# A change to a kernel

A Trainium2 kernel in raw Bass. Each change is traced through the code before it is run; then its result is given, and at the end why.

## The inputs

The reference program's inputs, by name, type and shape:

~~~text
L0_attn_x: float32 [4, 512, 256]
L0_attn_Wqkv: float32 [256, 768]
L0_attn_bqkv: float32 [768]
L0_attn_Wout: float32 [256, 256]
L0_attn_bout: float32 [256]
L0_ffn_gate_w: float32 [8, 256]
L0_ffn_gate_b: float32 [8]
L0_ffn_w1: float32 [8, 512, 256]
L0_ffn_b1: float32 [8, 512]
L0_ffn_w2: float32 [8, 256, 256]
L0_ffn_b2: float32 [8, 256]
L1_attn_Wq: float32 [256, 256]
L1_attn_bq: float32 [256]
L1_attn_Wk: float32 [128, 256]
L1_attn_bk: float32 [128]
L1_attn_Wv: float32 [128, 256]
L1_attn_bv: float32 [128]
L1_attn_Wo: float32 [256, 256]
L1_attn_bo: float32 [256]
L1_attn_rand_matrix: float32 [8, 16]
L1_ffn_W1: float32 [1024, 256]
L1_ffn_W2: float32 [256, 1024]
L1_ffn_W3: float32 [1024, 256]
~~~

## The kernel

This version passes the check below. Parts that the changes do not touch are left out, as marked.

~~~python
from contextlib import ExitStack
import numpy as np
import concourse.bass as bass
from concourse import mybir
ALU = mybir.AluOpType
ACT = mybir.ActivationFunctionType
F32 = mybir.dt.float32
F32R = mybir.dt.float32r
U32 = mybir.dt.uint32
I32 = mybir.dt.int32
AX_X = mybir.AxisListType.X
P = 128
BATCH, SEQ, D = 4, 512, 256
TOKENS = BATCH * SEQ
TILES = TOKENS // P
BATCH_P = P // BATCH
BT = SEQ // P
KC = D // P
EPS = 1e-5
E, I = 8, 256
IC = I // P
HID = 1024
HC = HID // P
H, HD = 16, 16
HALF = HD // 2
HKV = 8
MASK = -10000.0
SK = 64
NB = 2 * -(-((2 * TOKENS + E * (P - 1)) // P) // 2)
PAIRS = NB // 2
REAL = 2 * TOKENS
LO_ROW = 32
ROUND_P = 1.5 * 2.0 ** 23 * P
REC_W1 = KC * 2 * I
REC_W2 = IC * D
REC = REC_W1 + REC_W2 + 2 * IC
def f32(ap):
    return ap.bitcast(F32)
# ... lines 39 to 50 left out
class Norm:
    def __init__(self, nc, sem, g, tag, slots):
        self.nc, self.g, self.slots = nc, g, slots
# ... lines 54 to 74 left out
    def rstd(self, pool, b):
        nc, g, q = self.nc, self.g, self.slot(b)
        pool.wait_ge(self.var_done, b + 1)
        nc.gpsimd.tensor_tensor(g.var_eps[:, q, :], g.bn2[:, q, :, 1], g.eps[:, 0:BT], ALU.add) \
            .then_inc(self.eps_done, 1)
        pool.wait_ge(self.eps_done, b + 1)
        nc.gpsimd.tensor_tensor(g.rstd[:, q, :], g.var_eps[:, q, :], g.neg_half[:, 0:BT], ALU.pow) \
            .then_inc(self.rstd_done, 1)
    def normalise(self, dve, b, x_block):
        nc, g, q = self.nc, self.g, self.slot(b)
        dve.wait_ge(self.rstd_done, b + 1)
        if not isinstance(b, int) or b >= self.slots:
            dve.wait_ge(self.turned, b - self.slots + 1)
# ... lines 88 to 91 left out
    def turn(self, pe, b, banks):
        nc, g, q = self.nc, self.g, self.slot(b)
        pe.wait_ge(self.xn_done, b + 1)
        if not isinstance(b, int) or b >= self.slots:
            pe.wait_ge(self.lo_done, b - self.slots + 1)
        for k in range(KC):
            for i in range(BT):
                last = nc.tensor.transpose(g.ps[:, banks + k, i * P:(i + 1) * P],
                                           g.xn[:, q, i, k * P:(k + 1) * P], g.ident[:, :])
        last.then_inc(self.turned, 1)
    def high(self, act, b, banks, xt_hi):
        act.wait_ge(self.turned, b + 1)
        self.nc.scalar.activation(xt_hi, self.g.ps[:, banks:banks + KC, :], ACT.Copy) \
            .then_inc(self.hi_done, 1)
    def low(self, dve, b, banks, xt_hi, xt_lo):
        dve.wait_ge(self.hi_done, b + 1)
        self.nc.vector.tensor_tensor(xt_lo, self.g.ps[:, banks:banks + KC, :], f32(xt_hi),
                                     ALU.subtract).then_inc(self.lo_done, 1)
def program(nc, ins, out):
    with ExitStack() as ctx:
        sb = lambda n, shape, dt=F32: ctx.enter_context(nc.sbuf_tensor(n, shape, dt))
        sem = lambda n: ctx.enter_context(nc.semaphore(n))
        g = Shared()
        g.ps = ctx.enter_context(nc.psum_tensor("ps", [P, 8, 512], F32))
        g.x = sb("x", [P, TILES, D])
        g.turned_dram = [nc.dram_tensor(f"x_turned{n}", (TOKENS, D), F32, kind="Internal").ap() for n in range(2)]
        g.ident = sb("ident", [P, P])
# ... lines 119 to 123 left out
        g.rstd = sb("rstd", [P, BATCH, BT])
        g.ones = sb("ones", [P, P], F32R)
        g.strict = sb("strict", [P, P], F32R)
        g.column = sb("column", [P, P])
        g.ahead = sb("ahead", [P, P])
        g.blocks = sb("blocks", [P, NB])
        g.token = sb("token", [P, 2 * TILES])
# ... lines 131 to 134 left out
        g.minus_low = sb("minus_low", [P, 1])
# ... lines 136 to 147 left out
        ahead = lambda n, q, shape: nc.alloc_sbuf_tensor_at(f"{n}{q % 2}", shape, F32R, offset=nc.sbuf_top - (q + 1) * one)
# ... lines 149 to 151 left out
        ctx.enter_context(nc.sbuf_tensor("w_space", [P, one], F32, side="right"))
# ... lines 153 to 156 left out
        hadamard_stage(nc, g, ins, 1, out, sem("stored"))
# ... lines 158 to 165 left out
class Region:
    def __init__(self, nc, ctx, name, size):
# ... lines 168 to 170 left out
        ctx.enter_context(nc.sbuf_tensor(name, [P, size // 4], F32))
# ... lines 172 to 178 left out
def constants(nc, pool, g, done):
# ... lines 180 to 189 left out
    nc.gpsimd.iota(g.ahead[:, :], [[1, P]], base=0, channel_multiplier=-1, **exact).then_inc(done, 1)
    pool.wait_ge(done, 1)
    nc.gpsimd.tensor_scalar(g.strict[:, :], g.ahead[:, :], 0.0, None, ALU.is_gt)
    nc.gpsimd.tensor_scalar(g.minus_low[:, :], g.row[:, :], float(LO_ROW), -1.0, ALU.is_ge, ALU.mult).then_inc(done, 1)
    pool.wait_ge(done, 2)
    nc.gpsimd.tensor_scalar(g.row_e[:, :], g.minus_low[:, :], float(LO_ROW), None, ALU.mult).then_inc(done, 1)
    pool.wait_ge(done, 3)
    nc.gpsimd.tensor_tensor(g.row_e[:, :], g.row_e[:, :], g.row[:, :], ALU.add).then_inc(done, 1)
def experts_stage(nc, g, ins, which, x_dram):
    with ExitStack() as ctx:
        tag = f"moe{which}"
        sb = lambda n, shape, dt=F32: ctx.enter_context(nc.sbuf_tensor(f"{tag}_{n}", shape, dt))
# ... lines 202 to 208 stand in the diff
        top = sb("top", [P, TILES, 8])
        top_at = sb("top_at", [P, TILES, 8], U32)
        top_atf = sb("top_atf", [P, TILES, 2])
        margin = sb("margin", [P, TILES])
        route = sb("route", [P, 2, TILES])
        chosen = sb("chosen", [P, TILES, E], F32R)
        count = sb("count", [P, 4, E])
        pos = sb("pos", [P, 3, 2 * TILES])
        index = sb("index", [P, 2, NB], U32)
        owner = sb("owner", [P, NB])
        owner_i = sb("owner_i", [P, NB], I32)
        owner_row = sb("owner_row", [P, NB], F32R)
        b1_row = sb("b1_row", [P, 2 * IC * P], F32R)
        b2_row = sb("b2_row", [P, D], F32R)
        xs = sb("xs", [P, 2, 2, D])
# ... lines 224 to 230 stand in the diff
        b2_hi = units("b2_hi", [P, D], F32R)
        units.again()
        sig = units("sig", [P, 2, IC, P])
        y = units("y", [P, 2, 2, IC, P])
        yb = [units(f"yb{q}", [P, 2, 2, IC, P], F32R) for q in range(2)]
        made = units("made", [P, 2, 2, D])
        had_r = units("had_r", [P, 2, P], F32R)
        if which == 1:
            w3_raw = sb("w3_raw", [P, KC, HID])
# ... lines 240 to 242 left out
        slot_row = wide("slot_row", [P, 2 * TILES, P], F32R)
        wide.again()
        part = [wide(f"part{q}", [P, HC, D], F32R) for q in range(2)]
        narrow = Region(nc, ctx, f"{tag}_narrow", 16384)
# ... lines 247 to 253 stand in the diff
        slot_token = narrow("slot_token", [P, 2 * TILES, NB], F32R)
        index_f = narrow("index_f", [P, 6, NB])
        narrow.again()
        xb = [narrow(f"xb{q}", [P, 2, 2, KC, P], F32R) for q in range(2)]
        gated = narrow("gated", [P, 2, 2, IC, P])
# ... lines 259 to 267 stand in the diff
            sem("ranked"), sem("spread"), sem("tokens_ps"), sem("index_done"), sem("owner_done"))
        b1_turned, b_hi, b_row = sem("b1_turned"), sem("b_hi"), sem("b_row")
        xn_stored = sem("xn_stored")
        gathered = [sem(f"gathered{s}") for s in range(2)]
# ... lines 272 to 276 left out
        combined = sem("combined")
        norm = Norm(nc, sem, g, "norm", BATCH)
        split = lambda t, name: [(t[0][:, k, :], t[1][:, k, :], ins[name][:, k, :]) for k in range(KC)]
        flat = lambda ap: ap.rearrange("p a n -> p (a n)")
# ... lines 281 to 293 left out
        Y_BANK, O_BANK = g.ps[:, 6, :], g.ps[:, 7, :]
# ... lines 295 to 297 left out
        def _(sp):
            if which == 0:
                for b in range(BATCH):
                    sp.dma_start(g.x[:, b * BT:(b + 1) * BT, :], x_dram[:, b * BT:(b + 1) * BT, :]) \
                        .then_inc(x_here[b], 16)
                    if b == 0:
                        sp.dma_start(g.ident[:, :], ins["ident"]).then_inc(consts, 16)
            sp.dma_start(gate_w[:, :, :], ins["gate_w"]).then_inc(small_here, 16)
            sp.dma_start(gate_b[:, :], ins["gate_b"].rearrange("(a e) -> a e", a=1).partition_broadcast(P)) \
                .then_inc(small_here, 16)
            sp.dma_start(iota[:, :], ins["iota"]).then_inc(small_here, 16)
# ... lines 309 to 328 stand in the diff
                    sp.wait_ge(later_lo, j)
                sp.dma_start(later[:, 0:hi.shape[1]], source).then_inc(later_here, 16)
            if which == 1:
                sp.dma_start(w3_raw[:, :, :], ins["w3"]).then_inc(w3_here, 16)
            for s in range(2):
# ... lines 334 to 340 stand in the diff
        @block.gpsimd
        def _(pool):
            if which == 0:
                constants(nc, pool, g, pool_const)
# ... lines 345 to 366 stand in the diff
            def gather(j):
                if j >= 2:
                    pool.wait_ge(x_turned, j - 1)
                for i in range(2):
# ... lines 371 to 385 left out
        @block.tensor
        def _(pe):
            if which == 0:
                pe.wait_ge(consts, 16)
# ... lines 390 to 427 stand in the diff
                return nc.tensor.value_load(owner_i[0:1, n:n + 1], min_val=0, max_val=E - 1)
            def turn(j):
                pe.wait_ge(gathered[j % 2], 32 * (j // 2 + 1))
                for i in range(2):
                    for k in range(KC):
                        last = nc.tensor.transpose(x_bank(j)[:, (i * KC + k) * P:(i * KC + k + 1) * P],
                                                   xs[:, j % 2, i, k * P:(k + 1) * P], g.ident[:, :])
                last.then_inc(x_turned, 1)
            def first(j):
                mine = [expert(2 * j + i) for i in range(2)]
# ... lines 438 to 459 left out
            def second(j):
                mine = [expert(2 * j + i) for i in range(2)]
# ... lines 462 to 484 left out
            if which == 1:
                pe.wait_ge(later_lo, len(jobs))
                pe.wait_ge(y_done, PAIRS)
                for o in range(HC):
                    for q in range(2):
                        for i in range(HC):
                            odd = bin(o & i).count("1") % 2
                            last = nc.tensor.matmul(g.ps[:, o // 2, (o % 2) * D:(o % 2 + 1) * D], had_r[:, odd, :],
                                                    part[q][:, i, :], start=(q == 0 and i == 0),
                                                    stop=(q == 1 and i == HC - 1))
                last.then_inc(mixed, 1)
# ... lines 496 to 516 stand in the diff
                    act.wait_ge(h_ready, j - 1)
                nc.scalar.activation(xb[0][:, j % 2, :, :, :], x_bank(j), ACT.Copy).then_inc(xhi_done, 1)
            def sigmoid(j):
                act.wait_ge(h_ready, j + 1)
                if j:
                    act.wait_ge(gate_done, j)
                nc.scalar.activation(sig[:, :, :, :], h_part(j, 0), ACT.Sigmoid, scale=1.702).then_inc(sig_done, 1)
            def high_y(j):
# ... lines 525 to 527 left out
                nc.scalar.activation(yb[0][:, j % 2, :, :, :], Y_BANK, ACT.Copy).then_inc(yhi_done, 1)
            def out(j):
# ... lines 530 to 532 left out
                nc.scalar.activation(made[:, j % 2, :, :], O_BANK, ACT.Copy).then_inc(out_done, 1)
            def high_later(j):
                act.wait_ge(later_here, 16 * (j + 1))
                hi = jobs[j][0]
                nc.scalar.activation(hi, later[:, 0:hi.shape[1]], ACT.Copy).then_inc(later_hi, 1)
# ... lines 538 to 549 left out
            if which == 1:
# ... lines 551 to 553 left out
                nc.scalar.activation(g.w3[0][:, :, :], w3_raw[:, :, :], ACT.Copy).then_inc(w3_hi, 1)
                act.wait_ge(mixed, 1)
                nc.scalar.activation(flat(g.w2[0][:, :, :]), flat(g.ps[:, 0:4, :]), ACT.Copy, scale=HID ** -0.5) \
                    .then_inc(w2_hi, 1)
        @block.vector
        def _(dve):
            def low(b):
                norm.low(dve, b, 4 + 2 * (b % 2), xt[0][:, b % 2, :, :], xt[1][:, b % 2, :, :])
            def stats(b):
# ... lines 563 to 568 stand in the diff
                    stats(b + 1)
                norm.normalise(dve, b, x_block(b))
                if b:
# ... lines 572 to 676 stand in the diff
                                        f32(xb[0][:, j % 2, :, :, :]).rearrange("p i k s -> p (i k s)"),
                                        ALU.subtract).then_inc(xlo_done, 1)
            def gate(j):
# ... lines 680 to 682 left out
                nc.vector.tensor_tensor(gated[:, j % 2, :, :, :], h_part(j, 0), sig[:, :, :, :], ALU.mult) \
                    .then_inc(gate_done, 1)
            def product(j):
# ... lines 686 to 688 left out
                nc.vector.scalar_tensor_tensor(out=y[:, j % 2, :, :, :], in0=h_part(j, 1), scalar=1.0,
                                               in1=gated[:, j % 2, :, :, :], op0=ALU.add, op1=ALU.mult).then_inc(y_done, 1)
            def low_y(j):
                dve.wait_ge(yhi_done, j + 1)
                nc.vector.tensor_tensor(yb[1][:, j % 2, :, :, :].rearrange("p i c s -> p (i c s)"), Y_BANK,
                                        f32(yb[0][:, j % 2, :, :, :]).rearrange("p i c s -> p (i c s)"),
                                        ALU.subtract).then_inc(ylo_done, 1)
            def low_later(j):
                dve.wait_ge(later_hi, j + 1)
                hi, lo, _ = jobs[j]
                nc.vector.tensor_tensor(lo, later[:, 0:hi.shape[1]], f32(hi), ALU.subtract).then_inc(later_lo, 1)
            low_x(0)
            for j in range(PAIRS + 2):
# ... lines 702 to 704 left out
                    gate(j)
                    product(j)
                if 1 <= j <= PAIRS:
# ... lines 708 to 713 stand in the diff
            for b in range(BATCH):
                if which == 1 and b == 2:
                    dve.wait_ge(w2_hi, 1)
                    nc.vector.scalar_tensor_tensor(
# ... lines 718 to 726 stand in the diff
                            out=g.x[:, t, :], in0=back[:, b % 2, r, i, :], scalar=route[:, r, t:t + 1],
                            in1=g.x[:, t, :], op0=ALU.mult, op1=ALU.add)
                    last.then_inc(combined, 1)
def attention_stage(nc, g, ins):
    with ExitStack() as ctx:
        sb = lambda n, shape, dt=F32: ctx.enter_context(nc.sbuf_tensor(f"att_{n}", shape, dt))
        sem = Semaphores(nc, ctx, "att")
        xn = sb("xn", [P, BT, D])
        xt = [sb(f"xt{q}", [P, KC, SEQ], F32R) for q in range(2)]
        ct = [sb(f"ct{q}", [P, KC, SEQ], F32R) for q in range(2)]
        b_row = sb("b_row", [P, 3 * D], F32R)
# ... lines 738 to 752 left out
        b_hi = early("b_hi", [P, 3 * D], F32R)
# ... lines 754 to 758 left out
        consts, zeroed, ready, cleared = sem("consts"), sem("zeroed"), sem("ready"), sem("cleared")
# ... lines 760 to 772 left out
        norm = Norm(nc, sem, g, "norm", BATCH)
# ... lines 774 to 783 left out
        def _(sp):
            row = lambda ap: ap.rearrange("(a n) -> a n", a=1)
            sp.dma_start(rope_c[:, :, :], ins["rope_c"]).then_inc(consts, 16)
            sp.dma_start(rope_s[:, :, :], ins["rope_s"]).then_inc(consts, 16)
            sp.dma_start(mask[:, :], ins["mask"]).then_inc(consts, 16)
            sp.dma_start(bout[:, :], row(ins["bout"]).partition_broadcast(P)).then_inc(consts, 16)
            sp.wait_ge(zeroed, 1)
            for r in (0, LO_ROW):
                sp.dma_start(b_src[r:r + 1, :], row(ins["bqkv"])).then_inc(consts, 16)
# ... lines 793 to 802 left out
        def _(pool):
# ... lines 804 to 810 left out
            pool.wait_ge(consts, CONSTS)
# ... lines 812 to 828 left out
            def low(n):
                pool.wait_ge(hi_done, n + 1)
                b, i = n // BT, n % BT
                halves = rot[:, n % 2, :].rearrange("p (s h d) -> p s h d", s=2, d=HD)
                for s, (stack, hi, lo) in enumerate(((q_stack, 0, 1), (k_stack, 0, 2))):
                    last = nc.gpsimd.tensor_tensor(stack[:, b % 2, i, :, lo * HD:(lo + 1) * HD], halves[:, s, :, :],
                                                   f32(stack[:, b % 2, i, :, hi * HD:(hi + 1) * HD]), ALU.subtract)
                last.then_inc(lo_done, 1)
# ... lines 837 to 878 left out
        def _(pe):
# ... lines 880 to 885 left out
            def project(b, i, bank, cols, done):
                out = g.ps[:, bank, 0:cols.stop - cols.start]
                nc.tensor.matmul(out, g.ones[:, :], b_row[:, cols], start=True, stop=False)
                steps = [(k, a, c) for k in range(KC) for a, c in ((0, 0), (0, 1), (1, 0))]
# ... lines 890 to 899 left out
            def turn_stack(w, stack, bank, done):
                b, hp = w // PAIR, w % PAIR
                for i in range(BT):
                    flat = f32(stack[:, b % 2, i, :, :]).rearrange("p h c -> p (h c)")
# ... lines 904 to 975 left out
            def project_half(b, half, bank):
                pe.wait_ge(clo_done, 2 * b + 2)
                steps = [(k, a, c) for k in range(KC) for a, c in ((0, 0), (0, 1), (1, 0))]
# ... lines 979 to 1096 left out
        def _(act):
            def high_x(b, k, bank):
# ... lines 1099 to 1101 left out
                nc.scalar.activation(xt[0][:, k, :], g.ps[:, bank, :], ACT.Copy).then_inc(xhi_done, 1)
            def out_qk(b, i, bank):
# ... lines 1104 to 1108 left out
                nc.scalar.activation(qk[:, n % 2, :], g.ps[:, bank, :], ACT.Copy).then_inc(qk_out, 1)
            def out_v(b, i, bank):
# ... lines 1111 to 1113 left out
                nc.scalar.activation(v[:, b % 2, i, :, 0:HD], g.ps[:, bank, 0:D].rearrange("p (h d) -> p h d", d=HD),
                                     ACT.Copy).then_inc(v_out, 1)
            def high(b, i):
                n = 4 * b + i
                act.wait_ge(rot_done, n + 1)
                if b >= 2:
                    act.wait_ge(q2_ps, PAIR * (b - 1))
                halves = rot[:, n % 2, :].rearrange("p (s h d) -> p s h d", s=2, d=HD)
                cols = lambda stack: stack[:, b % 2, i, :, :].rearrange("p h (c d) -> p h c d", d=HD)
                twice = lambda s: halves[:, s, :, :].unsqueeze(2).to_broadcast([P, H, 2, HD])
                nc.scalar.activation(cols(q_stack)[:, :, 0:3:2, :], twice(0), ACT.Copy)
                nc.scalar.activation(cols(k_stack)[:, :, 0:2, :], twice(1), ACT.Copy).then_inc(hi_done, 1)
# ... lines 1126 to 1135 left out
            def exponentials(t):
# ... lines 1137 to 1141 left out
                for a in range(2):
                    act.wait_ge(st_ps, 2 * t + a + 1)
                    nc.scalar.activation(probs[:, w % 3, a, at:at + n], g.ps[:, 2 + a, 0:n], ACT.Exp,
                                         scale=HD ** -0.5).then_inc(exp_done, 1)
# ... lines 1146 to 1214 left out
        def _(dve):
# ... lines 1216 to 1274 left out
            def add(b, half, bank):
# ... lines 1276 to 1353 left out
def hadamard_stage(nc, g, ins, which, out, stored):
    with ExitStack() as ctx:
        tag = f"had{which}"
        sb = lambda n, shape, dt=F32: ctx.enter_context(nc.sbuf_tensor(f"{tag}_{n}", shape, dt))
        sem = Semaphores(nc, ctx, tag)
        g.xn = sb("xn", [P, 2, BT, D])
        xt = [sb(f"xt{q}", [P, 2, KC, SEQ], F32R) for q in range(2)]
# ... lines 1361 to 1370 left out
        norm = Norm(nc, sem, g, "norm", 2)
        UNITS = HC * BATCH
        x_block = x_of(g)
        bank = lambda n, half: 2 * (n % 2) + half
# ... lines 1375 to 1399 left out
        def _(pe):
            def turn(b):
                if b >= 2:
                    pe.wait_ge(x_added, b - 1)
                norm.turn(pe, b, pair(b))
# ... lines 1405 to 1439 left out
        def _(act):
# ... lines 1441 to 1445 left out
            def high(n):
                act.wait_ge(y_done, n + 1)
                if n >= 4:
                    act.wait_ge(second_done, n - 3)
                nc.scalar.activation(yhi[:, n % 4, :], y[:, n % 2, :], ACT.Copy).then_inc(yhi_done, 1)
# ... lines 1451 to 1464 left out
        def _(dve):
# ... lines 1466 to 1477 left out
            def low(n):
                dve.wait_ge(yhi_done, n + 1)
                nc.vector.tensor_tensor(ylo[:, n % 4, :], y[:, n % 2, :], f32(yhi[:, n % 4, :]), ALU.subtract) \
                    .then_inc(ylo_done, 1)
            def add(b):
# ... lines 1483 to 1510 left out
def features_stage(nc, g, ins):
# ... lines 1512 to 1521 left out
    with ExitStack() as ctx:
        sb = lambda n, shape, dt=F32: ctx.enter_context(nc.sbuf_tensor(f"fea_{n}", shape, dt))
        sem = Semaphores(nc, ctx, "fea")
        g.xn = sb("xn", [P, 2, BT, D])
        xt = [sb(f"xt{q}", [P, 2, KC, SEQ], F32R) for q in range(2)]
# ... lines 1527 to 1560 left out
        norm = Norm(nc, sem, g, "norm", 2)
# ... lines 1562 to 1639 left out
        def _(pe):
# ... lines 1641 to 1649 left out
            def turn(gr):
                pe.wait_ge(tables_done, gr + 1)
                norm.turn(pe, gr, 0)
            def project(gr, c):
                pe.wait_ge(norm.lo_done, gr + 1)
                steps = [(k, a, b) for k in range(KC) for a, b in ((0, 0), (0, 1), (1, 0))]
# ... lines 1656 to 1659 left out
            def tile(t):
# ... lines 1661 to 1668 left out
                steps = [(k, a, b) for k in range(KC) for a, b in ((0, 0), (0, 1), (1, 0))]
# ... lines 1670 to 1716 left out
            def project_context(it):
# ... lines 1718 to 1720 left out
                for i in range(BT):
                    steps = [(k, a, b) for k in range(KC) for a, b in ((0, 0), (0, 1), (1, 0))]
# ... lines 1723 to 1734 left out
        def _(act):
            act.wait_ge(rope_here, 32)
            act.wait_ge(bias_here, 16)
            def high(gr):
                if gr >= 2:
                    act.wait_ge(tile_ps, BT * (gr - 1))
                norm.high(act, gr, 0, xt[0][:, gr % 2, :, :])
# ... lines 1742 to 1766 left out
            def half_sines(t):
                act.wait_ge(apart_done, t + 1)
                flat = apart[:, t % 3, :, :, :].rearrange("p k h e -> p (k h e)")
# ... lines 1770 to 1908 left out
    b1 = a["L0_ffn_b1"].reshape(E, IC, P, 2).transpose(0, 2, 1, 3).reshape(E, P, 2 * IC)
# ... lines 1910 to 1942 left out
    arrays, ins = {}, {}
    for name, a in laid.items():
        arrays[f"in_{name}"] = _np.ascontiguousarray(a)
        ins[name] = nc.dram_tensor(f"in_{name}", a.shape, _mybir.dt.from_np(a.dtype), kind="ExternalInput").ap()
# ... lines 1947 to 1950 left out
~~~

## The check

Each version is built for the chip and then run in the instruction-level simulator with its race detector on. The run must end, and the outputs must be finite and agree with the reference within bounds. A version can fail by a data race, a semaphore race, a deadlock, NaN or inf, wrong values, a read of memory that it has not written, or a refusal by the build. The simulator fills memory that was never written with NaN and refuses most reads of bytes that still belong to an earlier tile.

## Change 1, to the kernel above

~~~diff
--- before.py
+++ after.py
@@ -202,7 +202,10 @@
         sem = Semaphores(nc, ctx, tag)
         w = [sb(f"w{q}", [P, E, REC_W1 + REC_W2], F32R) for q in range(2)]
         gate_w = sb("gate_w", [P, KC, E])
-        gate_r = [sb(f"gate_r{q}", [P, KC, E], F32R) for q in range(2)]
+        gate_r = sb("gate_r", [P, KC, 2, E], F32R)
+        both = sb("both", [2 * E, E])
+        across = sb("across", [2 * E, 2, SEQ])
+        b1_all = sb("b1_all", [P, E, 2 * IC])
         gate_b = sb("gate_b", [P, E])
         iota = sb("iota", [P, E])
         logits = sb("logits", [P, TILES, E])
@@ -224,7 +227,6 @@
         back = f32(w[0][:, :, :]).rearrange("p e n -> p (e n)")[:, 0:4 * BT * D] \
             .rearrange("p (s r t d) -> p s r t d", s=2, r=2, t=BT)
         units = Region(nc, ctx, f"{tag}_units", 20480)
-        raw = units("raw", [P, 2, REC])
         b1_src = units("b1_src", [P, 2 * IC, P])
         b1_hi = units("b1_hi", [P, 2 * IC * P], F32R)
         b2_src = units("b2_src", [P, D])
@@ -247,7 +249,9 @@
         xt = [narrow(f"xt{q}", [P, 2, KC, SEQ], F32R) for q in range(2)]
         narrow.again()
         pick = narrow("pick", [P, 2, TILES, E])
-        place = narrow("place", [P, TILES, E])
+        total = narrow("total", [P, E, TILES])
+        ahead = narrow("ahead", [P, E, TILES])
+        place = narrow("place", [P, E, TILES])
         spot = narrow("spot", [P, 2, TILES, E])
         past = narrow("past", [P, NB, E])
         slot_is = narrow("slot_is", [P, 2 * TILES, NB])
@@ -259,9 +263,12 @@
         later = narrow("later", [P, HID])
         consts, small_here, b2_here = sem("consts"), sem("small_here"), sem("b2_here")
         x_here = [sem(f"x_here{b}") for b in range(BATCH)]
-        rec_here = [sem(f"rec_here{s}") for s in range(2)]
+        rec_here = [sem(f"rec_here{e}") for e in range(E)]
+        b1_here, b1_filled = sem("b1_here"), sem("b1_filled")
         pool_const, hi_split, lo_split, zeroed = sem("pool_const"), sem("hi_split"), sem("lo_split"), sem("zeroed")
         gate_split, logits_ready, logits_added = sem("gate_split"), sem("logits_ready"), sem("logits_added")
+        gates_ps, gates_out, both_done = sem("gates_ps"), sem("gates_out"), sem("both_done")
+        top_done, at_done = sem("top_done"), sem("at_done")
         routed, margin_done, route_done, chosen_done = (
             sem("routed"), sem("margin_done"), sem("route_done"), sem("chosen_done"))
         ranked, spread, tokens_ps, index_done, owner_done = (
@@ -309,20 +316,17 @@
             sp.wait_ge(zeroed, 1)
             for r in (0, LO_ROW):
                 sp.dma_start(b2_src[r:r + E, :], ins["b2"]).then_inc(b2_here, 16)
+            sp.dma_start(b1_all[:, :, :], ins["moe"].rearrange("e p n -> p e n")[:, :, REC_W1 + REC_W2:REC]) \
+                .then_inc(b1_here, 16)
             def record(e):
-                if e >= 2:
-                    sp.wait_ge(hi_split, e - 1)
-                    sp.wait_ge(lo_split, e - 1)
-                sp.dma_start(raw[:, e % 2, :], ins["moe"][e]).then_inc(rec_here[e % 2], 16)
-            record(0)
-            record(1)
+                sp.dma_start(f32(w[1][:, e, :]), ins["moe"][e][:, 0:REC_W1 + REC_W2]).then_inc(rec_here[e], 16)
+            for e in range(E // 2):
+                record(e)
             for b in range(BATCH):
                 sp.wait_ge(norm.xn_done, b + 1)
                 sp.dma_start(by_tiles(g.xn_dram[:, :], b), g.xn[:, b, :, :]).then_inc(xn_stored, 16)
-                for e in (2 * b + 2, 2 * b + 3):
-                    if e < E:
-                        record(e)
-            sp.wait_ge(b_row, 2)
+                record(E // 2 + b)
+            sp.wait_ge(owner_done, 1)
             for j, (hi, _, source) in enumerate(jobs):
                 if j:
                     sp.wait_ge(later_hi, j)
@@ -334,7 +338,7 @@
                 sp.wait_ge(scattered[s], 16 * PAIRS)
             for b in range(BATCH):
                 if b >= 2:
-                    sp.wait_ge(combined, 2 * (b - 1))
+                    sp.wait_ge(combined, 2 * (b - 1) + 1)
                 for r in range(2):
                     sp.dma_start(back[:, b % 2, r, :, :], by_tiles(g.made_dram[r * TOKENS:(r + 1) * TOKENS, :], b)) \
                         .then_inc(back_here[b % 2], 16)
@@ -345,22 +349,12 @@
             nc.gpsimd.memset(b1_src[:, :, :], 0.0)
             nc.gpsimd.memset(b2_src[:, :], 0.0).then_inc(zeroed, 1)
             pool.wait_ge(zeroed, 1)
-            def low(e):
-                s = e % 2
-                pool.wait_ge(rec_here[s], 16 * (e // 2 + 1))
-                b1 = raw[:, s, REC_W1 + REC_W2:REC]
-                nc.gpsimd.tensor_copy(b1_src[:, :, e], b1)
-                nc.gpsimd.tensor_copy(b1_src[:, :, LO_ROW + e], b1)
-                pool.wait_ge(hi_split, e + 1)
-                nc.gpsimd.tensor_tensor(w[1][:, e, :], raw[:, s, 0:REC_W1 + REC_W2], f32(w[0][:, e, :]), ALU.subtract) \
-                    .then_inc(lo_split, 1)
-            norm.rstd(pool, 0)
-            norm.rstd(pool, 1)
             for b in range(BATCH):
-                if b + 2 < BATCH:
-                    norm.rstd(pool, b + 2)
-                low(2 * b)
-                low(2 * b + 1)
+                norm.rstd(pool, b)
+            pool.wait_ge(b1_here, 16)
+            for r in (0, LO_ROW):
+                last = nc.gpsimd.tensor_copy(b1_src[:, :, r:r + E], b1_all[:, :, :].rearrange("p e q -> p q e"))
+            last.then_inc(b1_filled, 1)
             pool.wait_ge(xn_stored, 16 * BATCH)
             pool.wait_ge(index_done, 1)
             at = lambda q, n: bass.IndirectOffsetOnAxis(ap=index[:, q, n:n + 1], axis=0)
@@ -390,38 +384,54 @@
             pe.wait_ge(gate_split, 2)
             def gates(b):
                 pe.wait_ge(norm.lo_done, b + 1)
-                steps = [(a, c, k) for k in range(KC) for a, c in ((0, 0), (0, 1), (1, 0))]
+                if b >= 2:
+                    pe.wait_ge(gates_out, b - 1)
+                bank = g.ps[:, 2 + b % 2, :]
+                nc.tensor.matmul(bank[0:2 * E, :], gate_r[:, 0, :, :].rearrange("p a e -> p (a e)"),
+                                 xt[0][:, b % 2, 0, :], start=True, stop=False, skip_group_check=True)
+                for k in range(KC):
+                    nc.tensor.matmul(bank[0:E, :], gate_r[:, k, 0, :], xt[1][:, b % 2, k, :],
+                                     start=False, stop=False, skip_group_check=True)
+                nc.tensor.matmul(bank[0:2 * E, :], gate_r[:, 1, :, :].rearrange("p a e -> p (a e)"),
+                                 xt[0][:, b % 2, 1, :], start=False, stop=True, skip_group_check=True) \
+                    .then_inc(gates_ps, 1)
+            def logits_of(b):
+                pe.wait_ge(gates_out, b + 1)
+                if b >= 2:
+                    pe.wait_ge(logits_added, b - 1)
                 for i in range(BT):
-                    t = b * BT + i
-                    for q, (a, c, k) in enumerate(steps):
-                        last = nc.tensor.matmul(g.ps[:, 0, t * E:(t + 1) * E], xt[a][:, b % 2, k, i * P:(i + 1) * P],
-                                                gate_r[c][:, k, :], start=(q == 0), stop=(q == len(steps) - 1))
+                    last = nc.tensor.matmul(g.ps[:, b % 2, i * E:(i + 1) * E], across[:, b % 2, i * P:(i + 1) * P],
+                                            both[:, :], start=True, stop=True)
                 last.then_inc(logits_ready, 1)
-            for b in range(BATCH):
-                norm.turn(pe, b, 4 + 2 * (b % 2))
-                if b:
-                    gates(b - 1)
-            gates(BATCH - 1)
-            pe.wait_ge(chosen_done, 1)
-            flat = chosen[:, :, :].rearrange("p t e -> p (t e)")
-            for s in range(1, TILES):
-                nc.tensor.matmul(g.ps[:, 1, s * E:TILES * E], g.ones[:, :], flat[:, 0:(TILES - s) * E],
-                                 start=(s == 1), stop=False, skip_group_check=True)
-            nc.tensor.matmul(g.ps[:, 1, 0:TILES * E], g.strict[:, :], flat, start=False, stop=True,
-                             skip_group_check=True)
-            for t in range(TILES):
-                last = nc.tensor.matmul(g.ps[:, 2, 0:E], g.ones[:, :], chosen[:, t, :],
-                                        start=(t == 0), stop=(t == TILES - 1))
-            last.then_inc(ranked, 1)
-            pe.wait_ge(spread, 2)
-            for n in range(2 * TILES):
-                last = nc.tensor.matmul(g.ps[:, 3, 0:NB], slot_row[:, n, :], slot_token[:, n, :],
-                                        start=(n == 0), stop=(n == 2 * TILES - 1))
-            last.then_inc(tokens_ps, 1)
-            pe.wait_ge(lo_split, E)
+            norm.turn(pe, 0, 4)
+            norm.turn(pe, 1, 6)
+            gates(0)
+            norm.turn(pe, 2, 4)
+            gates(1)
+            pe.wait_ge(both_done, 1)
+            logits_of(0)
+            norm.turn(pe, 3, 6)
+            gates(2)
+            logits_of(1)
+            gates(3)
+            logits_of(2)
+            pe.wait_ge(b1_filled, 1)
             for q in range(2 * IC):
                 last = nc.tensor.transpose(Y_BANK[:, q * P:(q + 1) * P], b1_src[:, q, :], g.ident[:, :])
             last.then_inc(b1_turned, 1)
+            logits_of(3)
+            pe.wait_ge(chosen_done, 1)
+            by_expert = chosen[:, :, :].rearrange("p t e -> p e t")
+            nc.tensor.matmul(g.ps[:, 2, 0:TILES * E], g.ones[:, :], by_expert, start=True, stop=True)
+            nc.tensor.matmul(g.ps[:, 3, 0:TILES * E], g.strict[:, :], by_expert, start=True, stop=True) \
+                .then_inc(ranked, 1)
+            for r in range(2):
+                pe.wait_ge(spread, r + 1)
+                for n in range(r * TILES, (r + 1) * TILES):
+                    last = nc.tensor.matmul(g.ps[:, 1, 0:NB], slot_row[:, n, :], slot_token[:, n, :],
+                                            start=(n == 0), stop=(n == 2 * TILES - 1))
+            last.then_inc(tokens_ps, 1)
+            pe.wait_ge(lo_split, E)
             pe.wait_ge(b_row, 2)
             pe.wait_ge(owner_done, 1)
             def expert(n):
@@ -496,21 +506,37 @@
         @block.scalar
         def _(act):
             def high(e):
-                act.wait_ge(rec_here[e % 2], 16 * (e // 2 + 1))
-                nc.scalar.activation(w[0][:, e, :], raw[:, e % 2, 0:REC_W1 + REC_W2], ACT.Copy).then_inc(hi_split, 1)
-            for b in range(BATCH):
+                act.wait_ge(rec_here[e], 16)
+                nc.scalar.activation(w[0][:, e, :], f32(w[1][:, e, :]), ACT.Copy).then_inc(hi_split, 1)
+            def high_norm(b):
+                if b >= 2:
+                    act.wait_ge(gates_ps, b - 1)
+                norm.high(act, b, 4 + 2 * (b % 2), xt[0][:, b % 2, :, :])
+            def out_of_gates(b):
+                act.wait_ge(gates_ps, b + 1)
                 if b >= 2:
                     act.wait_ge(logits_ready, b - 1)
-                norm.high(act, b, 4 + 2 * (b % 2), xt[0][:, b % 2, :, :])
-                high(2 * b)
-                high(2 * b + 1)
-            act.wait_ge(margin_done, 1)
-            nc.scalar.activation(route[:, 0, :], margin[:, :], ACT.Sigmoid, scale=-1.0).then_inc(route_done, 1)
-            nc.scalar.activation(route[:, 1, :], margin[:, :], ACT.Sigmoid).then_inc(route_done, 1)
+                nc.scalar.activation(across[:, b % 2, :], g.ps[0:2 * E, 2 + b % 2, :], ACT.Copy).then_inc(gates_out, 1)
+            high_norm(0)
+            high_norm(1)
+            out_of_gates(0)
+            high(0)
+            high_norm(2)
+            out_of_gates(1)
+            high(1)
+            high_norm(3)
+            out_of_gates(2)
+            high(2)
+            out_of_gates(3)
             act.wait_ge(b2_here, 32)
             nc.scalar.activation(b2_hi[:, :], b2_src[:, :], ACT.Copy).then_inc(b_hi, 1)
             act.wait_ge(b1_turned, 1)
             nc.scalar.activation(b1_hi[:, :], Y_BANK, ACT.Copy).then_inc(b_hi, 1)
+            for e in range(3, E):
+                high(e)
+            act.wait_ge(margin_done, 1)
+            nc.scalar.activation(route[:, 0, :], margin[:, :], ACT.Sigmoid, scale=-1.0).then_inc(route_done, 1)
+            nc.scalar.activation(route[:, 1, :], margin[:, :], ACT.Sigmoid).then_inc(route_done, 1)
             def high_x(j):
                 act.wait_ge(x_turned, j + 1)
                 if j >= 2:
@@ -563,6 +589,25 @@
                 if which == 0:
                     dve.wait_ge(x_here[b], 16)
                 norm.stats(dve, b, x_block(b))
+            def low_weights(e):
+                dve.wait_ge(hi_split, e + 1)
+                nc.vector.tensor_tensor(w[1][:, e, :], f32(w[1][:, e, :]), f32(w[0][:, e, :]), ALU.subtract) \
+                    .then_inc(lo_split, 1)
+            def choose(b):
+                mine = slice(b * BT, (b + 1) * BT)
+                dve.wait_ge(logits_ready, b + 1)
+                nc.vector.tensor_tensor(logits[:, mine, :],
+                                        g.ps[:, b % 2, 0:BT * E].rearrange("p (t e) -> p t e", e=E),
+                                        gate_b[:, :].unsqueeze(1).to_broadcast([P, BT, E]), ALU.add) \
+                    .then_inc(logits_added, 1)
+                dve.wait_ge(logits_added, b + 1)
+                for t in range(b * BT, (b + 1) * BT):
+                    last = nc.vector.max(top[:, t, :], logits[:, t, :])
+                last.then_inc(top_done, 1)
+                dve.wait_ge(top_done, b + 1)
+                for t in range(b * BT, (b + 1) * BT):
+                    last = nc.vector.max_index(top_at[:, t, :], top[:, t, :], logits[:, t, :])
+                last.then_inc(at_done, 1)
             stats(0)
             for b in range(BATCH):
                 if b + 1 < BATCH:
@@ -572,105 +617,120 @@
                     low(b - 1)
                 else:
                     dve.wait_ge(small_here, 48)
-                    nc.vector.tensor_copy(gate_r[0][:, :, :], gate_w[:, :, :]).then_inc(gate_split, 1)
+                    nc.vector.tensor_copy(gate_r[:, :, 0, :], gate_w[:, :, :]).then_inc(gate_split, 1)
+                    if which == 0:
+                        dve.wait_ge(consts, 16)
+                    nc.vector.tensor_tensor(both[:, :], g.ident[0:2 * E, 0:E], g.ident[0:2 * E, E:2 * E], ALU.add) \
+                        .then_inc(both_done, 1)
                     dve.wait_ge(gate_split, 1)
-                    nc.vector.tensor_tensor(gate_r[1][:, :, :], gate_w[:, :, :], f32(gate_r[0][:, :, :]),
+                    nc.vector.tensor_tensor(gate_r[:, :, 1, :], gate_w[:, :, :], f32(gate_r[:, :, 0, :]),
                                             ALU.subtract).then_inc(gate_split, 1)
+                if b >= 2:
+                    choose(b - 2)
             low(BATCH - 1)
-            dve.wait_ge(logits_ready, BATCH)
-            nc.vector.tensor_tensor(logits[:, :, :], g.ps[:, 0, 0:TILES * E].rearrange("p (t e) -> p t e", e=E),
-                                    gate_b[:, :].unsqueeze(1).to_broadcast([P, TILES, E]), ALU.add) \
-                .then_inc(logits_added, 1)
-            dve.wait_ge(logits_added, 1)
-            for t in range(TILES):
-                last = nc.vector.max(top[:, t, :], logits[:, t, :])
-            last.then_inc(routed, 1)
+            choose(2)
+            low_weights(0)
+            low_weights(1)
+            choose(3)
+            nc.vector.tensor_tensor(margin[:, :], top[:, :, 1], top[:, :, 0], ALU.subtract).then_inc(margin_done, 1)
+            dve.wait_ge(at_done, BATCH)
+            nc.vector.tensor_copy(top_atf[:, :, :], top_at[:, :, 0:2]).then_inc(routed, 1)
             dve.wait_ge(routed, 1)
-            nc.vector.tensor_tensor(margin[:, :], top[:, :, 1], top[:, :, 0], ALU.subtract).then_inc(margin_done, 1)
-            for t in range(TILES):
-                last = nc.vector.max_index(top_at[:, t, :], top[:, t, :], logits[:, t, :])
-            last.then_inc(routed, 1)
-            dve.wait_ge(routed, 2)
-            nc.vector.tensor_copy(top_atf[:, :, :], top_at[:, :, 0:2]).then_inc(routed, 1)
-            dve.wait_ge(routed, 3)
             for r in range(2):
                 last = nc.vector.tensor_tensor(pick[:, r, :, :], top_atf[:, :, r:r + 1].to_broadcast([P, TILES, E]),
                                                iota[:, :].unsqueeze(1).to_broadcast([P, TILES, E]), ALU.is_equal)
             last.then_inc(routed, 1)
-            dve.wait_ge(routed, 4)
+            dve.wait_ge(routed, 2)
             nc.vector.tensor_tensor(chosen[:, :, :], pick[:, 0, :, :], pick[:, 1, :, :], ALU.add) \
                 .then_inc(chosen_done, 1)
-            dve.wait_ge(route_done, 2)
-            nc.vector.tensor_scalar(route[:, :, :], route[:, :, :], 0.5, None, ALU.mult)
+            nc.vector.memset(count[:, 3, :], 1.0)
+            dve.wait_ge(b_hi, 2)
+            nc.vector.scalar_tensor_tensor(out=b1_row[:, :], in0=f32(b1_hi[:, :]), scalar=g.minus_low[:, :],
+                                           in1=Y_BANK, op0=ALU.mult, op1=ALU.add).then_inc(b_row, 1)
+            nc.vector.scalar_tensor_tensor(out=b2_row[:, :], in0=f32(b2_hi[:, :]), scalar=g.minus_low[:, :],
+                                           in1=b2_src[:, :], op0=ALU.mult, op1=ALU.add).then_inc(b_row, 1)
             padded, ends, starts = count[:, 0, :], count[:, 1, :], count[:, 2, :]
+            flat_of = lambda t: t[:, :, :].rearrange("p e t -> p (e t)")
+            in_tile = g.ps[:, 2, 0:TILES * E]
             dve.wait_ge(ranked, 1)
-            nc.vector.memset(count[:, 3, :], 1.0)
-            nc.vector.tensor_scalar(padded, g.ps[:, 2, 0:E], (P - 1) / 2, ROUND_P, ALU.add, ALU.add).then_inc(routed, 1)
+            nc.vector.tensor_tensor_scan(flat_of(total), f32(g.ones[:, 0:TILES * E]), in_tile, 0.0,
+                                         ALU.mult, ALU.add).then_inc(routed, 1)
+            nc.vector.tensor_reduce(padded, in_tile.rearrange("p (e t) -> p e t", e=E), AX_X, ALU.add) \
+                .then_inc(routed, 1)
+            dve.wait_ge(routed, 4)
+            nc.vector.tensor_scalar(padded, padded, (P - 1) / 2, ROUND_P, ALU.add, ALU.add).then_inc(routed, 1)
+            nc.vector.tensor_tensor(flat_of(ahead), flat_of(total), in_tile, ALU.subtract).then_inc(routed, 1)
             dve.wait_ge(routed, 5)
             nc.vector.tensor_scalar(padded, padded, ROUND_P, None, ALU.subtract).then_inc(routed, 1)
             dve.wait_ge(routed, 6)
+            nc.vector.tensor_tensor(flat_of(place), flat_of(ahead), g.ps[:, 3, 0:TILES * E], ALU.add) \
+                .then_inc(routed, 1)
+            dve.wait_ge(routed, 7)
             nc.vector.tensor_tensor_scan(ends, count[:, 3, :], padded, 0.0, ALU.mult, ALU.add).then_inc(routed, 1)
-            dve.wait_ge(routed, 7)
+            dve.wait_ge(routed, 9)
             nc.vector.tensor_tensor(starts, ends, padded, ALU.subtract).then_inc(routed, 1)
-            dve.wait_ge(routed, 8)
-            nc.vector.tensor_tensor(place[:, :, :], g.ps[:, 1, 0:TILES * E].rearrange("p (t e) -> p t e", e=E),
-                                    starts.unsqueeze(1).to_broadcast([P, TILES, E]), ALU.add).then_inc(routed, 1)
-            dve.wait_ge(routed, 9)
-            nc.vector.tensor_tensor(spot[:, :, :, :], pick[:, :, :, :],
-                                    place[:, :, :].unsqueeze(1).to_broadcast([P, 2, TILES, E]), ALU.mult) \
-                .then_inc(routed, 1)
             dve.wait_ge(routed, 10)
+            nc.vector.tensor_tensor(starts, starts, ahead[:, :, 0], ALU.subtract).then_inc(routed, 1)
+            dve.wait_ge(routed, 11)
+            nc.vector.tensor_tensor(place[:, :, :], place[:, :, :], starts.unsqueeze(2).to_broadcast([P, E, TILES]),
+                                    ALU.add).then_inc(routed, 1)
+            dve.wait_ge(routed, 12)
+            for r in range(2):
+                last = nc.vector.tensor_tensor(spot[:, r, :, :], pick[:, r, :, :],
+                                               place[:, :, :].rearrange("p e t -> p t e"), ALU.mult)
+            last.then_inc(routed, 1)
+            dve.wait_ge(routed, 13)
             nc.vector.tensor_reduce(pos[:, 0, :], spot[:, :, :, :].rearrange("p r t e -> p (r t) e"), AX_X, ALU.add) \
                 .then_inc(routed, 1)
-            dve.wait_ge(routed, 11)
+            dve.wait_ge(routed, 14)
             nc.vector.tensor_scalar(pos[:, 1, :], pos[:, 0, :], -(P - 1) / 2, ROUND_P, ALU.add, ALU.add) \
                 .then_inc(routed, 1)
-            dve.wait_ge(routed, 12)
+            dve.wait_ge(routed, 15)
             nc.vector.tensor_scalar(pos[:, 1, :], pos[:, 1, :], ROUND_P, None, ALU.subtract).then_inc(routed, 1)
-            dve.wait_ge(routed, 13)
+            dve.wait_ge(routed, 16)
             nc.vector.tensor_tensor(pos[:, 2, :], pos[:, 0, :], pos[:, 1, :], ALU.subtract)
             nc.vector.tensor_tensor(slot_is[:, :, :], g.blocks[:, :].unsqueeze(1).to_broadcast([P, 2 * TILES, NB]),
                                     pos[:, 1, :].unsqueeze(2).to_broadcast([P, 2 * TILES, NB]), ALU.is_equal) \
                 .then_inc(routed, 1)
-            dve.wait_ge(routed, 14)
+            dve.wait_ge(routed, 17)
             nc.vector.tensor_tensor(slot_token[:, :, :], slot_is[:, :, :],
-                                    g.token[:, :].unsqueeze(2).to_broadcast([P, 2 * TILES, NB]), ALU.mult) \
-                .then_inc(spread, 1)
+                                    g.token[:, :].unsqueeze(2).to_broadcast([P, 2 * TILES, NB]), ALU.mult)
             dve.wait_ge(xn_stored, 16 * BATCH)
-            nc.vector.tensor_tensor(slot_row[:, :, :], g.column[:, :].unsqueeze(1).to_broadcast([P, 2 * TILES, P]),
-                                    pos[:, 2, :].unsqueeze(2).to_broadcast([P, 2 * TILES, P]), ALU.is_equal) \
-                .then_inc(spread, 1)
+            for r in range(2):
+                mine = slice(r * TILES, (r + 1) * TILES)
+                nc.vector.tensor_tensor(slot_row[:, mine, :], g.column[:, :].unsqueeze(1).to_broadcast([P, TILES, P]),
+                                        pos[:, 2, mine].unsqueeze(2).to_broadcast([P, TILES, P]), ALU.is_equal) \
+                    .then_inc(spread, 1)
+            for e in range(2, 4):
+                low_weights(e)
             dve.wait_ge(tokens_ps, 1)
-            slots = g.ps[:, 3, 0:NB]
+            slots = g.ps[:, 1, 0:NB]
             nc.vector.tensor_scalar(index_f[:, 0, :], slots, float(TOKENS + 1), -float(TOKENS), ALU.is_ge, ALU.mult)
             nc.vector.scalar_tensor_tensor(out=index_f[:, 1, :], in0=slots, scalar=0.0, in1=g.stand_in[:, :],
                                            op0=ALU.is_equal, op1=ALU.mult)
             nc.vector.scalar_tensor_tensor(out=index_f[:, 2, :], in0=slots, scalar=0.0, in1=g.spare[:, :],
                                            op0=ALU.is_equal, op1=ALU.mult).then_inc(routed, 1)
-            dve.wait_ge(routed, 15)
+            dve.wait_ge(routed, 18)
             nc.vector.scalar_tensor_tensor(out=index_f[:, 3, :], in0=slots, scalar=-1.0, in1=index_f[:, 0, :],
                                            op0=ALU.add, op1=ALU.add)
             nc.vector.scalar_tensor_tensor(out=index_f[:, 5, :], in0=slots, scalar=-1.0, in1=index_f[:, 2, :],
                                            op0=ALU.add, op1=ALU.add).then_inc(routed, 1)
-            dve.wait_ge(routed, 16)
+            dve.wait_ge(routed, 19)
             nc.vector.tensor_tensor(index_f[:, 4, :], index_f[:, 3, :], index_f[:, 1, :], ALU.add).then_inc(routed, 1)
-            dve.wait_ge(routed, 17)
+            dve.wait_ge(routed, 20)
             nc.vector.tensor_copy(index[:, :, :], index_f[:, 4:6, :]).then_inc(index_done, 1)
             nc.vector.tensor_tensor(past[:, :, :], g.blocks[:, :].unsqueeze(2).to_broadcast([P, NB, E]),
                                     ends.unsqueeze(1).to_broadcast([P, NB, E]), ALU.is_ge).then_inc(routed, 1)
-            dve.wait_ge(routed, 18)
+            dve.wait_ge(routed, 21)
             nc.vector.tensor_reduce(owner[:, :], past[:, :, :], AX_X, ALU.add).then_inc(routed, 1)
-            dve.wait_ge(routed, 19)
+            dve.wait_ge(routed, 22)
             nc.vector.tensor_scalar(owner[:, :], owner[:, :], float(E - 1), None, ALU.min).then_inc(routed, 1)
-            dve.wait_ge(routed, 20)
+            dve.wait_ge(routed, 23)
             nc.vector.tensor_copy(owner_i[:, :], owner[:, :])
             nc.vector.tensor_scalar(owner_row[:, :], owner[:, :], g.row_e[:, :], None, ALU.is_equal) \
                 .then_inc(owner_done, 1)
-            dve.wait_ge(b_hi, 2)
-            nc.vector.scalar_tensor_tensor(out=b1_row[:, :], in0=f32(b1_hi[:, :]), scalar=g.minus_low[:, :],
-                                           in1=Y_BANK, op0=ALU.mult, op1=ALU.add).then_inc(b_row, 1)
-            nc.vector.scalar_tensor_tensor(out=b2_row[:, :], in0=f32(b2_hi[:, :]), scalar=g.minus_low[:, :],
-                                           in1=b2_src[:, :], op0=ALU.mult, op1=ALU.add).then_inc(b_row, 1)
+            for e in range(4, E):
+                low_weights(e)
             def low_x(j):
                 dve.wait_ge(xhi_done, j + 1)
                 nc.vector.tensor_tensor(xb[1][:, j % 2, :, :, :].rearrange("p i k s -> p (i k s)"), x_bank(j),
@@ -708,6 +768,8 @@
                     low_y(j - 1)
                 if 0 <= j - 2 < len(jobs):
                     low_later(j - 2)
+            dve.wait_ge(route_done, 2)
+            nc.vector.tensor_scalar(route[:, :, :], route[:, :, :], 0.5, None, ALU.mult).then_inc(combined, 1)
             if which == 1:
                 dve.wait_ge(w3_hi, 1)
                 nc.vector.tensor_tensor(g.w3[1][:, :, :], w3_raw[:, :, :], f32(g.w3[0][:, :, :]), ALU.subtract)
@@ -718,9 +780,11 @@
                         out=flat(g.w2[1][:, :, :]), in0=flat(g.ps[:, 0:4, :]), scalar=HID ** -0.5,
                         in1=f32(flat(g.w2[0][:, :, :])), op0=ALU.mult, op1=ALU.subtract)
                 dve.wait_ge(back_here[b % 2], 32 * (b // 2 + 1))
+                if b == 0:
+                    dve.wait_ge(combined, 1)
                 for r in range(2):
                     if r:
-                        dve.wait_ge(combined, 2 * b + 1)
+                        dve.wait_ge(combined, 2 * b + 2)
                     for i in range(BT):
                         t = b * BT + i
                         last = nc.vector.scalar_tensor_tensor(
~~~

### Trace

1. Hunks in order.
 - 202: `gate_r` becomes one tile `[P, KC, 2, E]`; `both`, `across` and `b1_all` are new.
 - 224: `raw` leaves the units region.
 - 247: `total` and `ahead` join narrow; `place` becomes `[P, E, TILES]`.
 - 259: eight `rec_here`; new semaphores.
 - 309: records go by DMA into `w[1]`; `later` waits `owner_done`.
 - 334: `combined` is offset by one.
 - 345: Pool loses its weight work and fills `b1_src` from `b1_all`.
 - 390: PE has transposed gates in banks 2/3, logits in banks 0/1, ranks in 2/3, tokens in bank 1.
 - 496: ACT is reordered.
 - 563 and 572: DVE gains `low_weights` and `choose`, and `routed` is renumbered.
 - 708 and 718: the `route` halving moves late and increments `combined`.

2. Gates. `gate_r[:, 0, :, :]` flattened is 16 stationary columns, hi then lo. With xt hi, rows 0-7 get hi·hi and rows 8-15 get lo·hi. The xt-lo matmuls write `bank[0:E, :]` with `start=False`. The first matmul starts all 16 rows, so every later write accumulates. On the Trainium skill's PSUM page, `first_mm` clears a bank by quadrant; only one group is open in this bank. `both[p, e]` is 1 at p = e and p = e + 8, so `across.T @ both` sums the two halves. The product keeps the three old terms.

3. Is bank reuse closed? `gates(2)` reuses bank 2 after `gates_out` 1, the read for b = 0. `logits_of(2)` reuses bank 0 after `logits_added` 1. `across` slot 0 is rewritten at b = 2 after `logits_ready` 1. xt slot 0 is rewritten by `high_norm(2)` after `gates_ps` 1, and `low(2)` follows `hi_done`. `norm.turn(pe, 2, 4)` has no wait of its own on banks 4/5, since slots is 4, but `gates(0)` ahead of it waits `lo_done` 1. `gates(1)` covers turn 3, and `gates(3)` covers the b1 transposes into bank 6. Ranks in 2/3 follow `gates_out` 3 and 4. Tokens in bank 1 follow `chosen_done`, hence `choose(3)`.

4. Does the four-engine cycle progress? DVE `choose(0)` comes after `normalise(2)` and `low(1)`. PE needs `xn_done` 3, `lo_done` 2, `gates_out` 1 and `both_done`, all available. `choose(1)` needs `turn 3` (`xn_done` 4, given just before), `gates(2)` (`lo_done` 3, `gates_out` 1) and `gates_out` 2. ACT reaches `out_of_gates(1)` after `high_norm(2)`, which needs `gates_ps` 1. `choose(2)` needs `gates(3)`, with `low(3)` already issued, and `gates_out` 3; `out_of_gates(2)` needs only `logits_ready` 1. `choose(3)` sits behind `b1_filled`, which needs only the four rstds and `b1_here`. `low_weights(0)` and `(1)` before it need `hi_split` 2, and records 0 to 3 are issued before any `xn_done` wait. ACT waits `b1_turned` before `high(3)`, and PE gives it before `logits_of(3)`. No cycle appears.

5. Weights. DMA fills `w[1]`, ACT reads it after `rec_here[e]`, and DVE subtracts in place after `hi_split` e+1. ACT runs e in order 0 to 7, so the count names the right record. Each record has its own semaphore and bytes, so the removed slot-reuse waits are not needed. PE still waits `lo_split` 8.

6. b1. `b1_all` is `[P, 8, 4]`, turned to `[P, 4, 8]`, copied to columns 0-7 and 32-39; other columns hold the memset zeros, ordered by `zeroed`. Only the second copy increments. Each Q7 core takes its own instructions in sequence and completion joins all eight, so the first copy is done too.

7. Units aliasing. b1_src is now at 0-2048, b1_hi to 4096, b2_src to 5120 and b2_hi to 6144. `sig` is 0-2048 and `y` 2048-10240 at most, so both lie on these. Do their writes come too soon? `sigmoid` waits `h_ready`, and PE passes `pe.wait_ge(b_row, 2)` before `first`, so every bias read has ended. The later set is 2048 + 4096 + 8192 + 4096 + 1024 = 19456 bytes, under 20480.
 The size of `y`, `[2,2,2,128]` floats, is 4096 bytes, so it ends at 6144; the conclusion stands.

8. Narrow. With NB = 40: 1024 + 3·512 + 1024 + 1280 + 5120 + 5120 + 960 = 16064, under 16384. `pick` lies on xt; it is written after `choose(3)`, hence after every gate matmul. `later` is at 12288 and lies on `slot_token` and `index_f`. SP now waits only `owner_done`; tokens are matmulled and `index` copied before that increment. This closes.

9. Rank arithmetic. `total` scans 128 expert-major counts with ones, `ahead` is exclusive, and `place` adds the strict rank. Then `starts - ahead[:, :, 0]` rebases each expert. `padded` is the reduced count, rounded as before. The DVE operands have one PSUM input each. `ones` has 128 columns, which equals TILES·E.

10. `routed` counts: top_atf 1, pick 2, total 3, reduce 4, padded add 5, ahead 6, padded subtract 7, place 8, ends 9, starts 10, rebased 11, place 12, spot 13, pos 14 to 16, slot_is 17. Each wait covers its producer: ends waits 7, place waits 6. The tail runs 18 to 23 likewise. `slot_token` has no increment now; PE waits `spread` from the next DVE op, and ScalarE/VectorE queues are strict FIFO, so it is done. `owner_i` before `owner_done` has the same form.

11. Removed early ordering: `g.minus_low` is now read sooner by `b1_row`. Is it written? For which = 0, `constants` runs on Pool before the b1 copies, and `b1_filled`, `b1_turned`, `b_hi` carry the order to DVE. `g.ident` for `both` has `dve.wait_ge(consts, 16)`.

12. `combined`: halving gives 1, b0 r0 2, b0 r1 3, b1 r0 4, b1 r1 5. SP waits 3 at b = 2 and 5 at b = 3; DVE waits 2 and 4 before r = 1. The first scale use waits 1. These agree.

13. Legality. `both` reads two slices that start in quadrant 0. `across` uses K = 16 from partition 0. The matmuls with `by_expert` give a 3-D `[P, 8, 16]` moving operand, step 8, with a 128-column 2-D output; element counts match, and the Trainium skill does not say the builder requires equal ranks. This stays a residue. SBUF grows about 4256 bytes (`across` 4096, `both` 32, `b1_all` 128); `one` and other allocations are left out, so no total can be formed. Thirteen semaphores are added; the total is likewise unseen.

14. Weighing: no printed line leads to a race, cycle or wrong value. The riskiest new access is the in-place `w[1]` subtraction, closed by `dve.wait_ge(hi_split, e + 1)`; next is units aliasing, closed by `pe.wait_ge(b_row, 2)`. The remaining doubt is a build refusal over space or the strided `by_expert` operand. The forecast is a pass.

Verdict before the run: it passes the check (chance of passing: 77 in 100).

### Result

The version passed the check. It also gave the right result on a Trainium2 chip.

## Why change 1 passed

A near version failed with a data race:

~~~text
RaceCondition: Single-core race (core 0)
WRITE(moe0_narrow_slot_token_72) without proper synchronization with prior op WRITE(moe0_narrow_later_77) that updates moe0_later_here to 16, but this WRITE only waited on moe0_later_here >= 0. The prior op is SDMA packets on HWDGE queue of SP (qSPDynamicHW) engines 0,1,2,3,4,5,6,7,8,9,10,11,12,13,14,15 (#23 on engine 0).
Prior Instruction I-110 :  SP DMACopy wait:S[moe0_b_row]>=2 out=[dt.float32@moe0_narrow_later_77_set:[[1024, 128], [1, 768]]] in=[dt.float32@in_wqkv_set:[[1536, 128], [1, 768]]] queue=qSPDynamicHW mode=Copy oob_is_err=True cce_op=AluOpType.bypass single_packet=False ant_dge_precooked=True  update:S[moe0_later_here]+=16
[cut]
~~~

From that version to this one:

~~~diff
--- before.py
+++ after.py
@@ -327,5 +327,5 @@
                 sp.dma_start(by_tiles(g.xn_dram[:, :], b), g.xn[:, b, :, :]).then_inc(xn_stored, 16)
                 record(E // 2 + b)
-            sp.wait_ge(b_row, 2)
+            sp.wait_ge(owner_done, 1)
             for j, (hi, _, source) in enumerate(jobs):
                 if j:
~~~

The place that broke in the near version is the scratch byte range shared by `later` and the routing tables. With NB = 40, `slot_token` covers bytes 9984 to 15104 of the narrow region and `index_f` 15104 to 16064. `later` begins at 12288, and its first DMA of 768 float32 columns ends at 15360, so it overlaps both.

The change moves the `b1_row` and `b2_row` writes ahead of the ranking chain. `b_row` therefore reaches 2 before `slot_token` is written. Before the change those writes followed `owner_done` on VectorE, so `sp.wait_ge(b_row, 2)` protected the tables by position.

The near version kept that wait. Its message shows the DMA into `later` with `wait:S[moe0_b_row]>=2` and a `slot_token` write that "only waited on moe0_later_here >= 0", which means no ordering at all.

Here `sp.wait_ge(owner_done, 1)` holds the DMA back. `owner_done` rises after the `tokens_ps` wait, which ends the matmul reads of `slot_token`, and after the copy of `index_f` into `index`. The deciding rule, from the message and the code: a wait must follow every access to the bytes reused, and `b_row` no longer does.

The trace in hindsight. Step 8 decided it. It placed `later` over `slot_token` and `index_f`, and closed the overlap with `owner_done`; the near run shows that this wait is needed. Its sum, 16064 bytes, recounts.

Step 4 is false where it says "`out_of_gates(2)` needs only `logits_ready` 1": it also waits `act.wait_ge(gates_ps, b + 1)`, which is 3. `gates(2)` supplies that, so the cycle argument survives. Step 7's "2048-10240 at most" was put right there: `y` ends at 6144.

Step 14 ranked `w[1]` and the units region above the overlap that actually failed in the near version.

Step 13 left three doubts, space and the number of semaphores (totals partly in left-out lines) and the rank of `by_expert`; the passing build and chip run settle all three for this kernel.

To carry over. When a producer is moved earlier, list every wait on its semaphore and check whether any of them also guarded reused bytes only because the producer used to come last. Add up the byte ranges of both lives of the region to see what that wait has to cover.
